# A change to a kernel

A Trainium2 kernel in Tile. Each change is traced through the code before it is run; then its result is given, and at the end why.

## The inputs

From the reference program:

~~~python
kernel_name = 'mk_conv_attn_hybrid_d4_conv_nhwc96_4543e3'
~~~

The reference program's inputs, by name, type and shape:

~~~text
x: float32 [4, 64, 64, 96]
L0_conv_in_proj_w: float32 [384, 96]
L0_conv_conv_w: float32 [192, 1, 3, 3]
L0_conv_conv_b: float32 [192]
L0_conv_x_proj_w: float32 [4, 38, 192]
L0_conv_dt_w: float32 [4, 192, 6]
L0_conv_dt_b: float32 [4, 192]
L0_conv_A_logs: float32 [768, 16]
L0_conv_Ds: float32 [768]
L0_conv_ln_w: float32 [192]
L0_conv_ln_b: float32 [192]
L0_conv_out_proj_w: float32 [96, 192]
L1_conv_in_proj_w: float32 [384, 96]
L1_conv_conv_w: float32 [192, 1, 3, 3]
L1_conv_conv_b: float32 [192]
L1_conv_x_proj_weight: float32 [4, 38, 192]
L1_conv_dt_projs_weight: float32 [4, 192, 6]
L1_conv_dt_projs_bias: float32 [4, 192]
L1_conv_A_logs: float32 [768, 16]
L1_conv_Ds: float32 [768]
L1_conv_ln_gamma: float32 [192]
L1_conv_ln_beta: float32 [192]
L1_conv_out_proj_w: float32 [96, 192]
L2_attn_Wqkv: float32 [96, 288]
L2_attn_bqkv: float32 [288]
L2_attn_Wff: float32 [96, 96]
L2_attn_bff: float32 [96]
L2_ffn_W1: float32 [384, 96]
L2_ffn_b1: float32 [384]
L2_ffn_W2: float32 [96, 384]
L2_ffn_b2: float32 [96]
L3_attn_Wqkv: float32 [96, 288]
L3_attn_bqkv: float32 [288]
L3_attn_Wff: float32 [96, 96]
L3_attn_bff: float32 [96]
L3_ffn_W1: float32 [384, 96]
L3_ffn_b1: float32 [384]
L3_ffn_W2: float32 [96, 384]
L3_ffn_b2: float32 [96]
~~~

## The kernel

This version passes the check below. Parts that the changes do not touch are left out, as marked.

~~~python
from contextlib import ExitStack
import concourse.bass as bass
import concourse.tile as tile
from concourse import mybir
from concourse.masks import make_identity
from concourse._compat import with_exitstack
F32 = mybir.dt.float32
F16 = mybir.dt.float16
BF16 = mybir.dt.bfloat16
F8 = mybir.dt.float8e5
AF = mybir.ActivationFunctionType
ALU = mybir.AluOpType
C = 96
D = 192
N = 16
R = 6
K = 4
HW = 64
L = HW * HW
T = 512
NT = L // T
TB = 1024
NTB = L // TB
J = 3
NG = 2
GN = N // NG
MANUAL = {mybir.EngineType.PE, mybir.EngineType.DVE, mybir.EngineType.Activation, mybir.EngineType.Pool}
POOL_N = (1, 4, 7, 10, 13)
@with_exitstack
def kernel_body(ctx: ExitStack, tc: tile.TileContext, ins, out, layers=(0, 1, 2, 3)):
    nc = tc.nc
    NB = out.shape[0]
    wp = ctx.enter_context(tc.tile_pool(name="wp", bufs=1))
    sp = ctx.enter_context(tc.tile_pool(name="sp", bufs=1))
    ps = ctx.enter_context(tc.tile_pool(name="ps", bufs=1, space=bass.MemoryType.PSUM))
    dr = ctx.enter_context(tc.tile_pool(name="dr", bufs=1, space=bass.MemoryType.DRAM))
    def st(shape, dtype, tag, bufs, name=None):
        return sp.tile(shape, dtype, tag=tag, name=name or tag, bufs=bufs)
    def psB():
        return ps.tile([128, TB], F32, tag="psB", name="psB", bufs=2)
    def psY():
        return ps.tile([128, TB], F32, tag="psY", name="psY", bufs=1)
    def psM(shape):
        return ps.tile(shape, F32, tag="psM", name="psM", bufs=2)
    def rep(shape, name):
        return st(shape, F32, "rep", 11, name)
    def flow(shape, name, dtype=F32):
        return st(shape, dtype, "flow", 6, name)
    def part(shape, name):
        return st(shape, F32, "part", 4, name)
    def wide(shape, name):
        return st(shape, F32, "wide", 4, name)
    def thin(shape, name):
        return st(shape, F32, "thin", 3, name)
    def small(shape, name, dtype=F32):
        return st(shape, dtype, name, 2, name)
    ident = wp.tile([128, 128], F32, tag="ident", name="ident")
    make_identity(nc, ident)
    mhalf = wp.tile([128, 32], F32, tag="mhalf", name="mhalf")
    nc.vector.memset(mhalf, -0.5)
    gmat = wp.tile([C, C], F32, tag="gmat", name="gmat")
    nc.sync.dma_start(gmat, ins["c_gmat"])
    hmask = wp.tile([C, C], F32, tag="hmask", name="hmask")
# ... lines 64 to 68 left out
    sel = wp.tile([96, N, 128], BF16, tag="sel", name="sel")
    for i in range(2):
        for h in range(2):
            nc.vector.tensor_copy(
                sel[:, i::2, 64 * h : 64 * h + 64],
                m32[0:96, N * i + h : N * i + N : 2].unsqueeze(2).broadcast_to([96, N // 2, 64]),
            )
    fold = wp.tile([128, 64], F32, tag="fold", name="fold")
    nc.vector.tensor_add(fold, ident[:, 0:64], ident[:, 64:128])
    minus = wp.tile([96, 2 * N], BF16, tag="minus", name="minus")
    nc.vector.tensor_scalar_mul(minus, m32[0:96], -1.0)
    def per_channel(name, cols, src, tag):
        t = wp.tile([128, J, cols], F32, tag=tag, name=tag)
        for i in range(2):
            nc.sync.dma_start(t[64 * i : 64 * i + 64], src.rearrange("(j c) k -> c j k", c=64))
        return t
    def scan_weights(li):
        p = f"L{li}_"
        a = wp.tile([128, K, J, N // 2], F32, tag=p + "a", name=p + "a")
# ... lines 88 to 97 left out
    W = {li: scan_weights(li) for li in layers if li < 2}
# ... lines 99 to 101 left out
        wf = w["wf"] = st([C, 9, D], F32, "wf", 1)
# ... lines 103 to 109 left out
    def tail_weights(li):
        p = f"L{li}_"
        lnw, lnb, ds = (per_channel(n, m, ins[p + n], p + n) for n, m in (("lnw", 1), ("lnb", 1), ("ds", K)))
        ow = st([128, J, C], F32, "w1", 1, "ow")
        dsum = small([128, J, 1], "dsum")
        dg = st([128, J, 128], F32, "dg", 1)
        for i in range(2):
            nc.sync.dma_start(ow[64 * i : 64 * i + 64], ins[p + "ow"].rearrange("(j c) o -> c j o", c=64))
        nc.vector.reduce_sum(dsum, ds, axis=mybir.AxisListType.X)
        for j in range(J):
            nc.vector.tensor_scalar_mul(dg[:, j, :], ident, dsum[:, j, :])
        return {"ow": ow, "lnw": lnw, "lnb": lnb, "dg": dg}
    def mlp_weights():
        at = [li for li in layers if li >= 2]
        n = len(at)
        ff = st([C + 1, n, C], F32, "w1", 1, "ff")
        w1 = st([C, n, 4 * C], F8, "wz", 1, "w1q")
        w2 = st([128, n, 3, C], F8, "dg", 1, "w2q")
        b1f = small([128, n, 3], "b1f")
        b2f = st([128, n, C], F32, "dtw", 1, "b2f")
        def quantized(q, src, shape):
            t = wide(shape, "wq")
            nc.sync.dma_start(t, src)
            nc.vector.tensor_copy(q, t, saturate=False)
        qkv = st([C + 1, n, 3 * C], F32, "wf", 1, "qkv")
        for a, li in enumerate(at):
            p = f"L{li}_"
            for t, name in ((qkv, "qkv"), (ff, "ff")):
                nc.sync.dma_start(t[0:C, a], ins[p + "w" + name])
                nc.sync.dma_start(t[C : C + 1, a], ins[p + "b" + name])
            quantized(w1[:, a], ins[p + "w1"], [C, 4 * C])
            quantized(w2[:, a], ins[p + "w2"].rearrange("(m p) c -> p m c", p=128), [128, 3, C])
            b1 = small([128, 3], "b1q", F8)
            quantized(b1, ins[p + "b1"], [128, 3])
            nc.vector.tensor_copy(b1f[:, a], b1)
            b2 = small([128, C], "b2q", F8)
            quantized(b2, ins[p + "b2"].partition_broadcast(128), [128, C])
            nc.vector.tensor_copy(b2f[:, a], b2)
        return {li: {"qkv": qkv[:, a], "ff": ff[:, a], "w1": w1[:, a], "w2": w2[:, a], "b1f": b1f[:, a], "b2f": b2f[:, a]}
                for a, li in enumerate(at)}
    def rsqrt(var, n, m, eps):
        t = small([n, m], f"rs{m}")
        nc.vector.tensor_scalar_add(t, var, eps)
        r = small([n, m], f"rstd{m}")
        nc.gpsimd.tensor_tensor(r, t, mhalf[0:n, 0:m], ALU.pow)
        return r
    MORE = 2
    eps = wp.tile([128, 1], F32, tag="eps", name="eps")
    nc.vector.memset(eps, 1e-5)
    def conv_pieces(w, xin, xc, zg, done):
        norms = []
        for i in range(2):
# ... lines 162 to 192 left out
        rows = T // HW
# ... lines 194 to 210 left out
        for t in range(NT):
# ... lines 212 to 216 left out
            for j in range(J):
# ... lines 218 to 240 left out
                if j == J - 1:
                    done[0] += 1
                yield False
    def tail_pieces(w, units, y, xc, zg, xin, xout, wide=wide, thin=thin, psM=psM):
        U = 256
        for t in units:
            while t * U >= flushed(y):
                yield False
            tt = slice(t * U, (t + 1) * U)
# ... lines 250 to 260 left out
            tot, nmean, dev = (small([128, 4], n) for n in ("ytot", "ynm", "ydev"))
            def statistics(q, pt):
                for i in range(2):
                    c = slice(2 * q + i, 2 * q + i + 1)
# ... lines 265 to 280 left out
                    nc.tensor.matmul(o, xu[:, j, tok], w["dg"][:, j, :], start=False, stop=True)
# ... lines 282 to 294 left out
            def normalize(q):
                for i in range(2):
                    c = 2 * q + i
                    nc.scalar.activation(
                        yn[:, q, :, i, :], yt[:, q, i], AF.Identity, bias=nb[:, c : c + 1], scale=rstd[:, c : c + 1]
                    )
            normalize(0)
            yield False
            for q in range(2):
# ... lines 304 to 317 left out
                if q == 0:
                    normalize(1)
                yield True
                xo = thin([C, 2, 128], "xn")
                pos = [None, None]
                for i in range(2):
                    half = slice(64 * i, 64 * i + 64)
                    po = pos[i] = psM([C, 128])
                    nc.tensor.matmul(po, ident[0:C, 0:C], xr[:, i, tok], start=True, stop=False)
                    for j in range(J):
                        nc.tensor.matmul(po, w["ow"][half, j, :], gt[half, j, :], start=False, stop=(j == J - 1))
                yield True
                for i in range(2):
                    nc.scalar.copy(xo[:, i, :], pos[i])
                    nc.sync.dma_start(xout[i][:, at], xo[:, i, :])
    def pieces(li, k, t):
        if li == 0:
            if k in (0, 2):
                tt = t if k == 0 else NTB - 1 - t
                img = lambda v: v[:, tt * TB : (tt + 1) * TB]
                view = lambda v: v if k == 0 else v[:, ::-1]
                return img, [(view, lambda o: o)], lambda py, v: [
                    (py[:, s * T : (s + 1) * T], view(v)[:, s * T : (s + 1) * T]) for s in range(2)
                ]
            cols = TB // HW
            tt = t if k == 1 else NTB - 1 - t
            img = lambda v: v.rearrange("p (h w) -> p h w", w=HW)[:, :, tt * cols : (tt + 1) * cols]
            def view(v):
                v = v.rearrange("p h w -> p w h")
                return v if k == 1 else v[:, ::-1, ::-1]
            return img, [(view, lambda o: o.rearrange("p (w h) -> p w h", h=HW))], lambda py, v: [
                (py[:, s * T : (s + 1) * T], view(v)[:, s * cols // 2 : (s + 1) * cols // 2]) for s in range(2)
            ]
        img = lambda v: v[:, t * TB : (t + 1) * TB]
        if k == 0:
            return img, [(lambda v: v, lambda o: o)], None
        s = 1 << k
        n = TB // (s * HW)
        def by_row(r):
            return (
                lambda v: v.rearrange("p (a i b j) -> p i a b j", i=s, j=s, b=HW // s)[:, r],
                lambda o: o.rearrange("p (a b i j) -> p i a b j", i=s, j=s, b=HW // s)[:, r],
            )
        def by_band(a):
            return (
                lambda v: v.rearrange("p (a i b j) -> p a b i j", i=s, j=s, b=HW // s)[:, a],
                lambda o: o.rearrange("p (a b i j) -> p a b i j", i=s, j=s, b=HW // s)[:, a],
            )
        def resumed(py, v):
            v = v.rearrange("p (a i b j) -> p a b i j", i=s, j=s, b=HW // s)
            return [(py[:, a * TB // n : (a + 1) * TB // n], v[:, a]) for a in range(n)]
        return img, [by_row(r) for r in range(s)] if s < n else [by_band(a) for a in range(n)], resumed
    def imaged(li, k, v):
        return v.rearrange("p (h w) -> p h w", h=HW) if li == 0 and k in (1, 3) else v
    def prepare(ph, k, t):
        li = phases[ph][0]
        img, views, resumed = pieces(li, k, t)
        p = {"views": views, "img": img, "resumed": resumed, "dus": [None] * J, "deltas": [None] * J}
        xs, deltas = [], []
# ... lines 377 to 379 left out
        def weights():
            if t == 0:
                xp = st([128, J, 76], F32, "xp", 1)
                nc.sync.dma_start(xp, ins[f"L{li}_xp"][k])
                dtw = st([76, J, 128], F32, "dtw", 1)
                nc.sync.dma_start(dtw[64:76], ins[f"L{li}_dtw"][k])
                order[0] = (xp, dtw)
# ... lines 387 to 394 left out
        def permute(j):
            xs.append(st([128, TB], F32, "xs", 3))
            for src, dst in views:
                nc.scalar.copy(dst(xs[j]), src(raws[j]))
        def project(s, j):
            if j == 0:
                pps.append(psM([76, T]))
            nc.tensor.matmul(
                pps[s], order[0][0][:, j, :], xs[j][:, halves[s]], start=(j == 0), stop=(j == J - 1)
            )
        def rows(s):
            if s == 0:
                p["parts"] = st([96, TB], BF16, "spB", 2)
                p["bc"] = dr.tile([4 * N, TB], F32, tag="bc", name="bc", bufs=2)
            rests.append(thin([76, T], "proj"))
            nc.scalar.copy(rests[s], pps[s])
            nc.sync.dma_start(p["bc"][:, halves[s]], rests[s][0 : 4 * N])
        def cut(s, q):
            of = taken.pop(s) if q else pps[s][0 : 2 * N]
            nc.scalar.copy(p["parts"][32 * q : 32 * q + 32, halves[s]], of)
        def take(s, q):
            of = taken[s] = psM([2 * N, T])
            part = slice(0, 32 * q + 32)
            nc.tensor.matmul(of, ident[0 : 2 * N, 0 : 2 * N], rests[s][0 : 2 * N], start=True, stop=False)
            nc.tensor.matmul(of, minus[part], p["parts"][part, halves[s]], start=False, stop=True)
        def steps(s, j):
            pds.append(psM([128, T]))
            nc.tensor.matmul(
                pds[-1], order[0][1][64:76, j, :], rests[s][64:76], start=True, stop=True
            )
        def biased(s, j):
            if s == 0:
                deltas.append(st([128, TB], F32, "delta", 3))
            nc.scalar.activation(
                deltas[j][:, halves[s]], pds[J * s + j], AF.Identity, bias=W[li]["dtb"][:, j, k : k + 1]
            )
        def softplus():
            for j in range(J):
                nc.scalar.activation(deltas[j], deltas[j], AF.Softplus)
        def inputs(j):
            nc.gpsimd.tensor_mul(xs[j], deltas[j], xs[j])
        def twice(key, j, i, h):
            if i == 0 and h == 0:
                p[key][j] = [st([128, TB], F32, "dup", 12, key[:-1]) for _ in range(2)]
            of = (deltas if key == "deltas" else xs)[j]
            nc.sync.dma_start(p[key][j][i][64 * h : 64 * h + 64], of[64 * i : 64 * i + 64])
        plan = {}
        def at(place, what, *arg):
            plan.setdefault(place, []).append((what, *arg))
# ... lines 444 to 469 left out
    def rows_of(at, g):
        first = (at * NG + g) * J * GN
        out = []
        for n in range(g * GN, (g + 1) * GN):
            for v in (0, 1):
                if v or n in POOL_N:
                    out.append((first + n - g * GN - (7 if v else 9), at, v, n))
        return sorted(out)
    def spread(task):
        _, at, v, n = task
        r = reps[at, v, n] = rep([128, TB], "crep" if v else "brep")
        row = 2 * N * v + N * (n % 2) + n - n % 2
        for h in range(2):
            nc.sync.dma_start(r[64 * h : 64 * h + 64], made[at]["bc"][row + h].partition_broadcast(64))
    def begin(i):
        at, g, j, n = tiles[i]
# ... lines 486 to 493 left out
        at, g, j, n = tiles[i]
# ... lines 495 to 500 left out
    def decays(i, out):
        at, g, j, n = tiles[i]
        ph, k, t = blocks[at]
        nc.scalar.activation(
            out, made[at]["deltas"][j][n % 2], AF.Exp, scale=W[phases[ph][0]]["a"][:, k, j, n // 2 : n // 2 + 1]
        )
    def product(i):
        at, g, j, n = tiles[i]
        if n not in POOL_N:
            nc.vector.tensor_mul(scanned[i][0], scanned[i][0], made[at]["dus"][j][n % 2])
    def scan(i):
        at, g, j, n = tiles[i]
# ... lines 513 to 523 left out
    def weigh(i):
        at, g, j, n = tiles[i]
        f = scanned[i][1]
        nc.gpsimd.tensor_mul(f[:, 0:TB], f[:, 1:], reps[at, 1, n])
    def recall(i):
        at, g, j, n = tiles[i]
        ph, k, t = blocks[at]
        if k:
            sums[at, j] = imaged(phases[ph][0], k, part([128, TB], "yold"))
            nc.sync.dma_start(sums[at, j], made[at]["img"](yd[ph][:, j, :]))
    def resume(i):
        at, g, j, n = tiles[i]
        py = sums[at, g, j] = psY()
        if g == 0 and blocks[at][1] == 0:
            return
        old = sums.pop((at, j))
        if g == 0:
            parts = made[at]["resumed"](py, old)
        else:
            parts = [(py[:, s * T : (s + 1) * T], old[:, s * T : (s + 1) * T]) for s in range(2)]
        banks = len(parts) * T // TB
        for m, (o, v) in enumerate(parts):
            nc.tensor.matmul(o, ident, v, start=(m % banks == 0), stop=False)
    def gather(i):
        at, g, j, n = tiles[i]
        py = sums[at, g, j]
        two = [scanned.pop(e)[1] for e in (i - 1, i)]
        fresh = g == 0 and blocks[at][1] == 0 and n == 1
# ... lines 552 to 558 left out
    def flush(i):
        at, g, j, n = tiles[i]
        ph, k, t = blocks[at]
        py = sums.pop((at, g, j))
        if g < NG - 1:
            sums[at, j] = part([128, TB], "ysum")
            nc.scalar.copy(sums[at, j], py)
            return
        yb = imaged(phases[ph][0], k, part([128, TB], "ynew"))
        for src, dst in made[at]["views"]:
            nc.scalar.copy(src(yb), dst(py))
        nc.sync.dma_start(made[at]["img"](yd[ph][:, j, :]), yb)
    def token_norm(xt):
        mv = small([128, 32, 2], "tmv")
        for q in range(32):
            ts = small([128, 6], "tst")
            nc.vector.bn_stats(ts, xt[q // 8][:, q % 8, :])
            nc.vector.bn_aggr(mv[:, q, :], ts)
        return mv, rsqrt(mv[:, :, 1], 128, 32, 1e-5)
    def normed_block(xt, t, mv, rstd):
        pn = psB()[0:C, 0:T]
        for q in range(4):
            a = 4 * t + q
            tn = thin([128, C], "tn")
            nc.vector.tensor_scalar(
                tn, xt[t // 2][:, a % 8, :], mv[:, a, 0:1], rstd[:, a : a + 1], ALU.subtract, ALU.mult
            )
            nc.tensor.transpose(pn[:, q * 128 : (q + 1) * 128], tn, ident)
        return pn
    def attention(li, xt):
        w = W[li]
        mv, rstd = token_norm(xt)
        tnT = [st([C + 1, TB], F32, "dup", 12, "tnT") for _ in range(NTB)]
        for tn in tnT:
            nc.gpsimd.memset(tn[C : C + 1, :], 1.0)
        pkv = psY()[0:C, 0:C]
        for t in range(NT):
            pn = normed_block(xt, t, mv, rstd)
            tn = tnT[t // 2][:, t % 2 * T : t % 2 * T + T]
            nc.scalar.copy(tn[0:C], pn)
            for q in range(4):
                a = 4 * t + q
                pk = psM([128, 2 * C])
                nc.tensor.matmul(pk, tn[:, q * 128 : (q + 1) * 128], w["qkv"][:, C:], start=True, stop=True)
                kv = flow([128, 2 * C], "kv")
                nc.scalar.copy(kv, pk)
                nc.tensor.matmul(pkv, kv[:, 0:C], kv[:, C:], start=(a == 0), stop=(a == 31))
        kvm = thin([C, C], "kvm")
        nc.vector.tensor_mul(kvm, pkv, hmask)
        for t in range(NT):
            pq = psB()[0:C, 0:T]
            nc.tensor.matmul(pq, w["qkv"][:, 0:C], tnT[t // 2][:, t % 2 * T : t % 2 * T + T], start=True, stop=True)
            qT = flow([C, T], "qT")
            nc.scalar.copy(qT, pq)
            pv = psM([C, T])
            nc.tensor.matmul(pv, kvm, qT, start=True, stop=True)
            yT = flow([C + 1, T], "yT")
            nc.gpsimd.memset(yT[C : C + 1, :], 1.0)
            nc.scalar.copy(yT[0:C, :], pv)
            po = psM([128, 4, 128])
            for q in range(4):
                nc.tensor.matmul(po[:, q, 0:C], yT[:, q * 128 : (q + 1) * 128], w["ff"], start=True, stop=True)
            xb = xt[t // 2][:, t % 2 * 4 : t % 2 * 4 + 4, :]
            nc.vector.tensor_add(xb, po[:, :, 0:C], xb)
    def feed_forward(li, xt):
        w = W[li]
        mv, rstd = token_norm(xt)
        for t in range(NT):
            pn = normed_block(xt, t, mv, rstd)
            tq = st([C, T], F8, "delta", 3, "tq")
            nc.vector.tensor_copy(tq, pn, saturate=False)
            hq = st([128, 3, T], F8, "delta", 3, "hq")
            for m in range(3):
                ph = psM([128, T])
                nc.tensor.matmul(ph, w["w1"][:, m * 128 : (m + 1) * 128], tq, start=True, stop=True)
                h16 = flow([128, T], "h16", F16)
                nc.scalar.copy(h16, ph)
                r16 = flow([128, T], "r16", F16)
                nc.vector.tensor_scalar(r16, h16, w["b1f"][:, m : m + 1], 0.0, ALU.add, ALU.max)
                nc.vector.tensor_copy(hq[:, m, :], r16, saturate=False)
            po = psY()[:, 0:T].rearrange("p (q c) -> p q c", c=128)
            for q in range(4):
                for m in range(3):
                    nc.tensor.matmul(
                        po[:, q, 0:C], hq[:, m, q * 128 : (q + 1) * 128], w["w2"][:, m, :],
                        start=(m == 0), stop=(m == 2),
                    )
            o16 = st([128, 4, C], F16, "xs", 3, "o16")
            nc.scalar.copy(o16, po[:, :, 0:C])
            ob = st([128, 4, C], F16, "xs", 3, "ob")
            nc.vector.tensor_add(ob, o16, w["b2f"].unsqueeze(1).broadcast_to([128, 4, C]))
            xb = xt[t // 2][:, t % 2 * 4 : t % 2 * 4 + 4, :]
            nc.vector.tensor_add(xb, ob, xb)
    pairs = NB // 2
    phases = [(li, pair) for li in (0, 1) if li in layers for pair in range(pairs)]
    xcd, zgd, yd = (
        [dr.tile([128, J, L], F32, tag=f"{n}{ph}", name=f"{n}{ph}") for ph in range(len(phases))]
        for n in ("xcd", "zgd", "yd")
    )
    xd = {(li, b): dr.tile([C, L], F32, tag=f"xd{li}{b}", name=f"xd{li}{b}") for li in (0, 1) for b in range(NB)}
    xof = {b: ins["x"][b] for b in range(NB)}
    xins = []
    for li, pair in phases:
        two = (2 * pair, 2 * pair + 1)
        xins.append([xof[b] for b in two])
        xof.update({b: xd[li, b] for b in two})
    done = [[0] for _ in phases]
    cw, tw = {}, {}
    def conv(ph):
        li = phases[ph][0]
        if li not in cw:
            cw[li] = conv_weights(li)
        yield from conv_pieces(cw[li], xins[ph], xcd[ph], zgd[ph], done[ph])
    def flushed(y):
        return L if y is not yd[-1] else max(0, (now[0] - 8) // per - (len(blocks) - NTB)) * TB
    def tail(ph, units=range(L // 256), **slots):
        li, pair = phases[ph]
        if li not in tw:
            tw[li] = tail_weights(li)
        yield from tail_pieces(
            tw[li], units, yd[ph], xcd[ph], zgd[ph], xins[ph], [xd[li, 2 * pair + i] for i in range(2)], **slots
        )
    def behind(ph):
        if ph == 0:
            yield from convs[0]
        if ph + 1 < len(phases) and ph == 0:
            yield from conv(1)
        if ph > 0:
            yield from tail(ph - 1)
            if ph + 1 < len(phases):
                yield from conv(ph + 1)
        if ph + 1 == len(phases):
            yield from tail(ph, range(rest))
    blocks = [(ph, k, t) for ph in range(len(phases)) for k in range(K) for t in range(NTB)]
    tiles = [(at, g, j, n) for at in range(len(blocks)) for g in range(NG) for j in range(J)
             for n in range(g * GN, (g + 1) * GN)]
    per = NG * J * GN
    made, reps, sums, states, scanned, order = {}, {}, {}, {}, {}, [None]
    end = len(tiles)
    now, rest = [0], (L - TB) // 256
    with tc.manual_schedule(engines=MANUAL):
# ... lines 700 to 706 left out
        aside, holds, todo = None, False, {}
        def advance():
            nonlocal aside, holds
            holds = next(aside, None) if aside is not None else None
            if holds is None:
                aside = None
        rows = [row for at in range(len(blocks)) for g in range(NG) for row in rows_of(at, g)]
# ... lines 714 to 764 left out
        while aside is not None:
            advance()
    count = [0]
    def bank(shape):
        count[0] += 1
        if count[0] % 2:
            return psM(shape)
        b = psB()[0 : shape[0], 0:T]
        if len(shape) == 2:
            return b[:, 0 : shape[1]]
        return b[:, 0 : shape[1] * shape[2]].rearrange("p (a b) -> p a b", b=shape[2])
    for _ in tail(len(phases) - 1, range(rest, L // 256), wide=rep, thin=flow, psM=bank):
        pass
    W.update(mlp_weights())
    for b in range(NB):
        xt = [st([128, 8, C], F32, "dup", 12, "xt") for _ in range(NTB)]
        for t in range(NT):
            xb = rep([C, T], "xb")
            nc.sync.dma_start(xb, xof[b][:, t * T : (t + 1) * T])
            pt = psM([128, 4, 128])
            for q in range(4):
                nc.tensor.transpose(pt[:, q, 0:C], xb[:, q * 128 : (q + 1) * 128], ident[0:C, 0:C])
            nc.scalar.copy(xt[t // 2][:, t % 2 * 4 : t % 2 * 4 + 4, :], pt[:, :, 0:C])
        for li in (2, 3):
            if li in layers:
                attention(li, xt)
                feed_forward(li, xt)
        for t in range(NTB):
            nc.sync.dma_start(out[b, t * TB : (t + 1) * TB].rearrange("(a p) c -> p a c", p=128), xt[t])
def lay_out(inputs):
    import numpy as np
    a = {}
    x = np.asarray(inputs["x"])
    a["x"] = x.transpose(0, 3, 1, 2).reshape(x.shape[0], C, L)
    names = {
        0: ("x_proj_w", "dt_w", "dt_b", "ln_w", "ln_b"),
        1: ("x_proj_weight", "dt_projs_weight", "dt_projs_bias", "ln_gamma", "ln_beta"),
    }
    for li, (xp, dtw, dtb, lnw, lnb) in names.items():
        g = {k: np.asarray(inputs[f"L{li}_conv_{k}"]) for k in
             ("in_proj_w", "conv_w", "conv_b", xp, dtw, dtb, "A_logs", "Ds", lnw, lnb, "out_proj_w")}
        p = f"L{li}_"
        a[p + "win"] = g["in_proj_w"].T
        a[p + "cw"] = g["conv_w"].reshape(D, 9).T
        a[p + "cb"] = g["conv_b"].reshape(D, 1)
        px, pd = g[xp].reshape(K, R + 2 * N, J, 64), g[dtw].reshape(K, J, 64, R)
        both = np.zeros((K, 128, J, 76), np.float32)
        back = np.zeros((K, 12, J, 128), np.float32)
        for i in range(2):
            half = slice(64 * i, 64 * i + 64)
            both[:, half, :, 16 * i : 16 * i + 16] = px[:, R : R + N].transpose(0, 3, 2, 1)
            both[:, half, :, 32 + 16 * i : 48 + 16 * i] = px[:, R + N :].transpose(0, 3, 2, 1)
            both[:, half, :, 64 + R * i : 64 + R * (i + 1)] = px[:, :R].transpose(0, 3, 2, 1)
            back[:, R * i : R * (i + 1), :, half] = pd.transpose(0, 3, 1, 2)
        a[p + "xp"], a[p + "dtw"] = both, back
        a[p + "dtb"] = g[dtb].T
        a[p + "alog"] = g["A_logs"].reshape(K, D, N)
        a[p + "ds"] = g["Ds"].reshape(K, D).T
        a[p + "lnw"] = g[lnw].reshape(D, 1)
        a[p + "lnb"] = g[lnb].reshape(D, 1)
        a[p + "ow"] = g["out_proj_w"].T
    for li in (2, 3):
        p, q = f"L{li}_", f"L{li}_attn_"
        a[p + "wqkv"] = np.asarray(inputs[q + "Wqkv"])
        a[p + "bqkv"] = np.asarray(inputs[q + "bqkv"]).reshape(1, 3 * C)
        a[p + "wff"] = np.asarray(inputs[q + "Wff"])
        a[p + "bff"] = np.asarray(inputs[q + "bff"]).reshape(1, C)
        q = f"L{li}_ffn_"
        a[p + "w1"] = np.asarray(inputs[q + "W1"]).T
        a[p + "b1"] = np.asarray(inputs[q + "b1"]).reshape(3, 128).T
        a[p + "w2"] = np.asarray(inputs[q + "W2"]).T
        a[p + "b2"] = np.asarray(inputs[q + "b2"])
    a["c_gmat"] = np.kron(np.eye(C // 3), np.full((3, 3), 1.0 / 3.0)).astype(np.float32)
    a["c_hmask"] = np.kron(np.eye(C // 16), np.full((16, 16), 0.25)).astype(np.float32)
    return {k: np.ascontiguousarray(v) for k, v in a.items()}
def build(a, layers=(0, 1, 2, 3)):
    import concourse.bacc as bacc
    import numpy as np
    nc = bacc.Bacc("TRN2", target_bir_lowering=False, num_devices=1)
    arrays = {f"in_{k}": v for k, v in a.items()}
    aps = {
        k: nc.dram_tensor(f"in_{k}", v.shape, mybir.dt.from_np(v.dtype), kind="ExternalInput").ap()
        for k, v in a.items()
    }
    out = nc.dram_tensor("out_0", (a["x"].shape[0], L, C), F32, kind="ExternalOutput").ap()
    with tile.TileContext(nc) as tc:
        kernel_body(tc, aps, out, layers=layers)
    return nc, arrays
def kernel(**inputs):
    from concourse.bass_utils import run_bass_kernel_spmd as run
    a = lay_out(inputs)
    nc, arrays = build(a)
    r = run(nc, [arrays], core_ids=[0])
    return r.results[0]["out_0"].reshape(a["x"].shape[0], HW, HW, C)
~~~

## The check

Each version is built for the chip and then run in the instruction-level simulator with its race detector on. The run must end, and the outputs must be finite and agree with the reference within bounds. A version can fail by a data race, a semaphore race, a deadlock, NaN or inf, wrong values, a read of memory that it has not written, or a refusal by the build. The simulator fills memory that was never written with NaN and refuses most reads of bytes that still belong to an earlier tile. Tile gives a tile its slot at its first write; tiles of one tag take their slots in the order in which the code first writes them, while other ready work may be reordered; a deadlock over slots is found when the kernel is built. The race detector takes semaphore waits and drains, with what follows from them, as order. Queue order serves between TensorE's matmuls and transposes, except in the row-tile case below; on another engine it does not order a compute instruction's write after an earlier compute instruction's read, whatever the distance. It also counts as data races, when nothing orders them, two engines on one PSUM bank and 32-partition quadrant, reads included; two matmuls from different row tiles of one tiling mode into one bank and quadrant; and two Pool instructions in which different Q7 cores both read or both write the same 16 partitions, the cores being counted from each operand's start partition. A wait on an engine's compute instruction covers its earlier compute instructions. Most reads of SBUF or PSUM bytes last written under another tensor's name are refused, padding included.

## Change 1, to the kernel above

~~~diff
--- before.py
+++ after.py
@@ -73,6 +73,8 @@
                 sel[:, i::2, 64 * h : 64 * h + 64],
                 m32[0:96, N * i + h : N * i + N : 2].unsqueeze(2).broadcast_to([96, N // 2, 64]),
             )
+    ident8 = wp.tile([128, 128], F8, tag="ident8", name="ident8")
+    nc.vector.tensor_copy(ident8, ident, saturate=False)
     fold = wp.tile([128, 64], F32, tag="fold", name="fold")
     nc.vector.tensor_add(fold, ident[:, 0:64], ident[:, 64:128])
     minus = wp.tile([96, 2 * N], BF16, tag="minus", name="minus")
@@ -121,38 +123,35 @@
         return {"ow": ow, "lnw": lnw, "lnb": lnb, "dg": dg}
     def mlp_weights():
         at = [li for li in layers if li >= 2]
-        n = len(at)
-        ff = st([C + 1, n, C], F32, "w1", 1, "ff")
+        n = max(len(at), 1)
         w1 = st([C, n, 4 * C], F8, "wz", 1, "w1q")
-        w2 = st([128, n, 3, C], F8, "dg", 1, "w2q")
-        b1f = small([128, n, 3], "b1f")
-        b2f = st([128, n, C], F32, "dtw", 1, "b2f")
+        b1f = st([128, n, 3], F32, "b1f", 1)
+        held = st([128, n * (6 * C + 1) + n * 3 * C // 4], F32, "wf", 1, "pj")
+        pj = held[:, 0 : n * (6 * C + 1)].rearrange("p (n c) -> p n c", n=n)
+        w2 = held[:, n * (6 * C + 1) :].bitcast(F8).rearrange("p (n m c) -> p n m c", n=n, m=3)
         def quantized(q, src, shape):
             t = wide(shape, "wq")
             nc.sync.dma_start(t, src)
+            yield False
+            yield False
             nc.vector.tensor_copy(q, t, saturate=False)
-        qkv = st([C + 1, n, 3 * C], F32, "wf", 1, "qkv")
         for a, li in enumerate(at):
             p = f"L{li}_"
-            for t, name in ((qkv, "qkv"), (ff, "ff")):
-                nc.sync.dma_start(t[0:C, a], ins[p + "w" + name])
-                nc.sync.dma_start(t[C : C + 1, a], ins[p + "b" + name])
-            quantized(w1[:, a], ins[p + "w1"], [C, 4 * C])
-            quantized(w2[:, a], ins[p + "w2"].rearrange("(m p) c -> p m c", p=128), [128, 3, C])
+            nc.sync.dma_start(pj[0:C, a, 0 : 2 * C], ins[p + "wqkv"][:, C:])
+            nc.sync.dma_start(pj[C : C + 1, a, 0 : 2 * C], ins[p + "bqkv"][:, C:])
+            nc.sync.dma_start(pj[0 : C + 1, a, 2 * C : 3 * C + 1], ins[p + "wqt"])
+            nc.sync.dma_start(pj[0:C, a, 3 * C + 1 : 4 * C + 1], ins[p + "wff"])
+            nc.sync.dma_start(pj[C : C + 1, a, 4 * C + 1 : 5 * C + 1], ins[p + "bff"])
+            yield from quantized(w1[:, a], ins[p + "w1"], [C, 4 * C])
+            yield from quantized(w2[:, a], ins[p + "w2"].rearrange("(m p) c -> p m c", p=128), [128, 3, C])
             b1 = small([128, 3], "b1q", F8)
-            quantized(b1, ins[p + "b1"], [128, 3])
+            yield from quantized(b1, ins[p + "b1"], [128, 3])
             nc.vector.tensor_copy(b1f[:, a], b1)
             b2 = small([128, C], "b2q", F8)
-            quantized(b2, ins[p + "b2"].partition_broadcast(128), [128, C])
-            nc.vector.tensor_copy(b2f[:, a], b2)
-        return {li: {"qkv": qkv[:, a], "ff": ff[:, a], "w1": w1[:, a], "w2": w2[:, a], "b1f": b1f[:, a], "b2f": b2f[:, a]}
-                for a, li in enumerate(at)}
-    def rsqrt(var, n, m, eps):
-        t = small([n, m], f"rs{m}")
-        nc.vector.tensor_scalar_add(t, var, eps)
-        r = small([n, m], f"rstd{m}")
-        nc.gpsimd.tensor_tensor(r, t, mhalf[0:n, 0:m], ALU.pow)
-        return r
+            yield from quantized(b2, ins[p + "b2"].partition_broadcast(128), [128, C])
+            nc.vector.tensor_copy(pj[:, a, 5 * C + 1 :], b2)
+            W[li] = {"pj": pj[0 : C + 1, a], "w1": w1[:, a], "w2": w2[:, a], "b1f": b1f[:, a],
+                     "b2f": pj[:, a, 5 * C + 1 :]}
     MORE = 2
     eps = wp.tile([128, 1], F32, tag="eps", name="eps")
     nc.vector.memset(eps, 1e-5)
@@ -241,7 +240,7 @@
                 if j == J - 1:
                     done[0] += 1
                 yield False
-    def tail_pieces(w, units, y, xc, zg, xin, xout, wide=wide, thin=thin, psM=psM):
+    def tail_pieces(w, units, y, xc, zg, xin, xout, tokens, wide=wide, thin=thin, psM=psM):
         U = 256
         for t in units:
             while t * U >= flushed(y):
@@ -318,18 +317,25 @@
                 if q == 0:
                     normalize(1)
                 yield True
-                xo = thin([C, 2, 128], "xn")
+                xo = thin([128, 2, C] if tokens else [C, 2, 128], "xn")
                 pos = [None, None]
                 for i in range(2):
                     half = slice(64 * i, 64 * i + 64)
-                    po = pos[i] = psM([C, 128])
-                    nc.tensor.matmul(po, ident[0:C, 0:C], xr[:, i, tok], start=True, stop=False)
+                    po = pos[i] = psM([128, C] if tokens else [C, 128])
+                    if tokens:
+                        nc.tensor.matmul(po, xr[:, i, tok], ident[0:C, 0:C], start=True, stop=False)
+                    else:
+                        nc.tensor.matmul(po, ident[0:C, 0:C], xr[:, i, tok], start=True, stop=False)
                     for j in range(J):
-                        nc.tensor.matmul(po, w["ow"][half, j, :], gt[half, j, :], start=False, stop=(j == J - 1))
+                        g, o = gt[half, j, :], w["ow"][half, j, :]
+                        g, o = (g, o) if tokens else (o, g)
+                        nc.tensor.matmul(po, g, o, start=False, stop=(j == J - 1))
                 yield True
                 for i in range(2):
                     nc.scalar.copy(xo[:, i, :], pos[i])
-                    nc.sync.dma_start(xout[i][:, at], xo[:, i, :])
+                    nc.sync.dma_start(xout[i][at] if tokens else xout[i][:, at], xo[:, i, :])
+            if tokens:
+                ready[0] = t + 1
     def pieces(li, k, t):
         if li == 0:
             if k in (0, 2):
@@ -568,101 +574,202 @@
         for src, dst in made[at]["views"]:
             nc.scalar.copy(src(yb), dst(py))
         nc.sync.dma_start(made[at]["img"](yd[ph][:, j, :]), yb)
-    def token_norm(xt):
-        mv = small([128, 32, 2], "tmv")
-        for q in range(32):
-            ts = small([128, 6], "tst")
-            nc.vector.bn_stats(ts, xt[q // 8][:, q % 8, :])
-            nc.vector.bn_aggr(mv[:, q, :], ts)
-        return mv, rsqrt(mv[:, :, 1], 128, 32, 1e-5)
-    def normed_block(xt, t, mv, rstd):
-        pn = psB()[0:C, 0:T]
-        for q in range(4):
-            a = 4 * t + q
-            tn = thin([128, C], "tn")
-            nc.vector.tensor_scalar(
-                tn, xt[t // 2][:, a % 8, :], mv[:, a, 0:1], rstd[:, a : a + 1], ALU.subtract, ALU.mult
+    Q = TB // 128
+    class Step:
+        def __init__(self, engine, us, take=(), give=(), wait=(), mark=None, forks=()):
+            self.engine, self.us, self.take, self.give = engine, us, take, give
+            self.wait, self.mark, self.forks = wait, mark, forks
+    def run(threads, pools):
+        busy, marks = {}, {}
+        pools = {tag: [[0.0, slot] for slot in slots] for tag, slots in pools.items()}
+        state = [[0.0, order, thread, next(thread), {}] for order, thread in enumerate(threads)]
+        def start(s):
+            at, step = max(s[0], busy.get(s[3].engine, 0.0)), s[3]
+            for m in step.wait:
+                if m not in marks:
+                    return None
+                at = max(at, marks[m])
+            for tag in step.take:
+                if not pools[tag]:
+                    return None
+                at = max(at, min(free for free, _ in pools[tag]))
+            return at
+        while state:
+            at, _, s = min((a, s[1], s) for s in state if (a := start(s)) is not None)
+            step, got = s[3], []
+            for tag in step.take:
+                got.append(min(pools[tag], key=lambda slot: slot[0]))
+                pools[tag].remove(got[-1])
+                s[4][tag] = got[-1]
+            got = [slot[1] for slot in got]
+            s[0] = at + step.us + 0.15
+            if step.engine:
+                busy[step.engine] = at + step.us
+            for tag in step.give:
+                pools[tag].append([s[0], s[4].pop(tag)[1]])
+            if step.mark:
+                marks[step.mark] = s[0]
+            state += [[s[0], s[1] + (m + 1) / 100, f, next(f), {}] for m, f in enumerate(step.forks)]
+            try:
+                s[3] = s[2].send(got[0] if len(got) == 1 else got)
+            except StopIteration:
+                state.remove(s)
+    def normed(xt, ones):
+        yield Step("DVE", 3.1)
+        ts = small([128, Q, 2, 3], "tst")
+        for q in range(Q):
+            nc.vector.bn_stats(ts[:, q].rearrange("p h s -> p (h s)"), xt[:, q, :])
+        dif, tot, dev, rs, rstd, nb = (small([128, Q], n) for n in ("tdif", "ttot", "tdev", "trs", "trstd", "tnb"))
+        nc.vector.tensor_sub(dif, ts[:, :, 0, 1], ts[:, :, 1, 1])
+        nc.vector.tensor_add(tot, ts[:, :, 0, 1], ts[:, :, 1, 1])
+        nc.vector.tensor_add(dev, ts[:, :, 0, 2], ts[:, :, 1, 2])
+        nc.vector.scalar_tensor_tensor(dif, dif, C / 4, dif, ALU.mult, ALU.mult)
+        nc.vector.tensor_add(dev, dev, dif)
+        nc.vector.tensor_scalar(rs, dev, 1.0 / C, 1e-5, ALU.mult, ALU.add)
+        yield Step("POOL", 1.9)
+        nc.gpsimd.tensor_tensor(rstd, rs, mhalf[:, 0:Q], ALU.pow)
+        nc.gpsimd.tensor_mul(tot, tot, rstd)
+        to = yield Step("ACT", 3.9, take=("tn",) if ones else ("quants",))
+        tn = to if ones else to[:, 3, 0 : Q * C].rearrange("p (q c) -> p q c", c=C)
+        if ones:
+            nc.gpsimd.memset(tn[:, :, C : C + 1], 1.0)
+        nc.scalar.activation(nb, tot, AF.Copy, scale=-0.5)
+        for q in range(Q):
+            nc.scalar.activation(
+                tn[:, q, 0:C], xt[:, q, :], AF.Identity, bias=nb[:, q : q + 1], scale=rstd[:, q : q + 1],
+                **({} if ones else {"saturate": False})
             )
-            nc.tensor.transpose(pn[:, q * 128 : (q + 1) * 128], tn, ident)
-        return pn
-    def attention(li, xt):
-        w = W[li]
-        mv, rstd = token_norm(xt)
-        tnT = [st([C + 1, TB], F32, "dup", 12, "tnT") for _ in range(NTB)]
-        for tn in tnT:
-            nc.gpsimd.memset(tn[C : C + 1, :], 1.0)
-        pkv = psY()[0:C, 0:C]
-        for t in range(NT):
-            pn = normed_block(xt, t, mv, rstd)
-            tn = tnT[t // 2][:, t % 2 * T : t % 2 * T + T]
-            nc.scalar.copy(tn[0:C], pn)
+        pn = yield Step("PE", 2.9 if ones else 1.2, take=("psB",))
+        pn = pn[0 : C + ones]
+        for q in range(Q):
+            nc.tensor.matmul(
+                pn[:, q * 128 : (q + 1) * 128], tn[:, q, :], ident if ones else ident8, start=True, stop=True
+            )
+        return to, pn
+    def gram(b, li, t, xt, pg):
+        tn, pn = yield from normed(xt, 1)
+        tT = yield Step("ACT", 1.0, take=("tT",), give=("psB",))
+        nc.scalar.copy(tT, pn)
+        yield Step("PE", 2.2, take=("G",), give=("tn",))
+        for q in range(Q):
+            nc.tensor.matmul(pg, tn[:, q, :], tn[:, q, :], start=(q == 0), stop=(q == Q - 1))
+        yield Step("DVE", 0.3, give=("G",), mark=("gram", b, li, t))
+        if (b, li) not in grams:
+            grams[b, li] = st([C + 1, C + 1], F32, "gram", 4)
+            nc.vector.tensor_copy(grams[b, li], pg)
+        else:
+            nc.vector.tensor_add(grams[b, li], pg, grams[b, li])
+        return tT
+    def attention(b, pg):
+        for li in ends:
+            pj, g = W[li]["pj"], None
+            wk, wv = (pj[:, c * C : (c + 1) * C] for c in (0, 1))
+            wq, wo, out = pj[:, 2 * C : 3 * C + 1], pj[0:C, 3 * C + 1 : 4 * C + 1], pj[:, 4 * C + 1 :]
+            def product(rows, lhsT, rhs):
+                nc.tensor.matmul(pg[0:rows, 0:C], lhsT, rhs, start=True, stop=True)
+                return pg[0:rows, 0:C]
+            yield Step("PE", 0.4, take=("G",), wait=[("gram", b, li, t) for t in range(NTB)])
+            p = product(C + 1, grams[b, li], wk)
+            yield Step("ACT", 0.3)
+            gk = small([C + 1, C], "gm")
+            nc.scalar.copy(gk, p)
+            yield Step("PE", 0.4)
+            p = product(C, wv, gk)
+            yield Step("DVE", 0.3)
+            vk = small([C + 1, C], "gm")[0:C]
+            nc.vector.tensor_mul(vk, p, hmask)
+            yield Step("PE", 0.4)
+            p = product(C, vk, wo)
+            yield Step("ACT", 0.3)
+            nc.scalar.copy(out[0:C, 0:C], p)
+            yield Step("PE", 0.4)
+            p = product(C + 1, wq, out[:, 0:C])
+            yield Step("ACT", 0.3, give=("G",), mark=("mm", b, li))
+            grams[b, li] = st([C + 1, C], F32, "mm", 4)
+            nc.scalar.copy(grams[b, li], p)
+    def attended(b, li, xt, tT):
+        tag, n = ("psB", Q) if b < NB - 2 else ("psM", Q // 2)
+        yield Step(None, 0.0, wait=(("mm", b, li),))
+        for a in range(0, Q, n):
+            po = yield Step("PE", 0.28 * n, take=(tag,), give=("tT",) if a + n == Q else ())
+            po = (po if n == Q else late(po)).rearrange("p (q c) -> p q c", c=128)
+            for q in range(n):
+                o = (a + q) * 128
+                nc.tensor.matmul(po[:, q, 0:C], tT[:, o : o + 128], grams[b, li], start=True, stop=True)
+            yield Step("DVE", 1.0 if n == Q else 0.6, give=(tag,))
+            nc.vector.tensor_add(xt[:, a : a + n, :], po[:, :, 0:C], xt[:, a : a + n, :])
+    def feed_forward(key, w, xt):
+        quants, pn = yield from normed(xt, 0)
+        yield Step("DVE", 1.25, give=("psB",))
+        tq, hq = quants[0:C, 0], quants[:, 1:]
+        nc.vector.tensor_copy(tq, pn, saturate=False)
+        def hidden(m):
+            ph = yield Step("PE", 0.7, take=("psB",))
+            for h in range(2):
+                hh = slice(h * T, (h + 1) * T)
+                nc.tensor.matmul(ph[:, hh], w["w1"][:, m * 128 : (m + 1) * 128], tq[:, hh], start=True, stop=True)
+            h16 = yield Step("ACT", 1.0, take=("h16",), give=("psB",))
+            nc.scalar.copy(h16, ph)
+            yield Step("POOL", 1.2)
+            nc.gpsimd.tensor_scalar(h16, h16, w["b1f"][:, m : m + 1], 0.0, ALU.add, ALU.max)
+            yield Step("DVE", 0.75, give=("h16",), mark=("hq", *key, m))
+            nc.vector.tensor_copy(hq[:, m, :], h16, saturate=False)
+        def outer(h):
+            tag = "O" if key[0] < NB - 2 else "psM"
+            pz = yield Step("PE", 1.3, take=(tag,))
+            pz = (pz if tag == "O" else late(pz)).rearrange("p (q c) -> p q c", c=128)
             for q in range(4):
-                a = 4 * t + q
-                pk = psM([128, 2 * C])
-                nc.tensor.matmul(pk, tn[:, q * 128 : (q + 1) * 128], w["qkv"][:, C:], start=True, stop=True)
-                kv = flow([128, 2 * C], "kv")
-                nc.scalar.copy(kv, pk)
-                nc.tensor.matmul(pkv, kv[:, 0:C], kv[:, C:], start=(a == 0), stop=(a == 31))
-        kvm = thin([C, C], "kvm")
-        nc.vector.tensor_mul(kvm, pkv, hmask)
-        for t in range(NT):
-            pq = psB()[0:C, 0:T]
-            nc.tensor.matmul(pq, w["qkv"][:, 0:C], tnT[t // 2][:, t % 2 * T : t % 2 * T + T], start=True, stop=True)
-            qT = flow([C, T], "qT")
-            nc.scalar.copy(qT, pq)
-            pv = psM([C, T])
-            nc.tensor.matmul(pv, kvm, qT, start=True, stop=True)
-            yT = flow([C + 1, T], "yT")
-            nc.gpsimd.memset(yT[C : C + 1, :], 1.0)
-            nc.scalar.copy(yT[0:C, :], pv)
-            po = psM([128, 4, 128])
-            for q in range(4):
-                nc.tensor.matmul(po[:, q, 0:C], yT[:, q * 128 : (q + 1) * 128], w["ff"], start=True, stop=True)
-            xb = xt[t // 2][:, t % 2 * 4 : t % 2 * 4 + 4, :]
-            nc.vector.tensor_add(xb, po[:, :, 0:C], xb)
-    def feed_forward(li, xt):
-        w = W[li]
-        mv, rstd = token_norm(xt)
-        for t in range(NT):
-            pn = normed_block(xt, t, mv, rstd)
-            tq = st([C, T], F8, "delta", 3, "tq")
-            nc.vector.tensor_copy(tq, pn, saturate=False)
-            hq = st([128, 3, T], F8, "delta", 3, "hq")
-            for m in range(3):
-                ph = psM([128, T])
-                nc.tensor.matmul(ph, w["w1"][:, m * 128 : (m + 1) * 128], tq, start=True, stop=True)
-                h16 = flow([128, T], "h16", F16)
-                nc.scalar.copy(h16, ph)
-                r16 = flow([128, T], "r16", F16)
-                nc.vector.tensor_scalar(r16, h16, w["b1f"][:, m : m + 1], 0.0, ALU.add, ALU.max)
-                nc.vector.tensor_copy(hq[:, m, :], r16, saturate=False)
-            po = psY()[:, 0:T].rearrange("p (q c) -> p q c", c=128)
-            for q in range(4):
+                a = 4 * h + q
                 for m in range(3):
                     nc.tensor.matmul(
-                        po[:, q, 0:C], hq[:, m, q * 128 : (q + 1) * 128], w["w2"][:, m, :],
+                        pz[:, q, 0:C], hq[:, m, a * 128 : (a + 1) * 128], w["w2"][:, m, :],
                         start=(m == 0), stop=(m == 2),
                     )
-            o16 = st([128, 4, C], F16, "xs", 3, "o16")
-            nc.scalar.copy(o16, po[:, :, 0:C])
-            ob = st([128, 4, C], F16, "xs", 3, "ob")
-            nc.vector.tensor_add(ob, o16, w["b2f"].unsqueeze(1).broadcast_to([128, 4, C]))
-            xb = xt[t // 2][:, t % 2 * 4 : t % 2 * 4 + 4, :]
-            nc.vector.tensor_add(xb, ob, xb)
+            o16 = yield Step("ACT", 0.5, take=("o16",), give=(tag,), mark=("o", *key, h))
+            nc.scalar.copy(o16, pz[:, :, 0:C])
+            yield Step("POOL", 0.95)
+            nc.gpsimd.tensor_add(o16, o16, w["b2f"].unsqueeze(1).broadcast_to([128, 4, C]))
+            yield Step("DVE", 0.6, give=("o16",), mark=("x", *key, h))
+            xb = xt[:, 4 * h : 4 * h + 4, :]
+            nc.vector.tensor_add(xb, o16, xb)
+        yield Step(None, 0.0, forks=[hidden(m) for m in range(3)])
+        yield Step(None, 0.0, wait=[("hq", *key, m) for m in range(3)], forks=[outer(h) for h in range(2)])
+        yield Step(None, 0.0, give=("quants",), wait=[("o", *key, h) for h in range(2)])
+        yield Step(None, 0.0, wait=[("x", *key, h) for h in range(2)])
+    def quarter(b, t, pg):
+        fresh = [("tail", 4 * t + 3)] if b >= NB - 2 else []
+        xt = yield Step(None, 4.0, take=("xt",), wait=fresh)
+        nc.sync.dma_start(xt, xtd[b][t * TB : (t + 1) * TB].rearrange("(a p) c -> p a c", p=128))
+        for m, li in enumerate(ends):
+            if m == 0:
+                tT = yield from gram(b, li, t, xt, pg)
+            yield from attended(b, li, xt, tT)
+            yield from feed_forward((b, li, t), W[li], xt)
+            if m + 1 < len(ends):
+                tT = yield from gram(b, ends[m + 1], t, xt, pg)
+        yield Step(None, 3.0, give=("xt",))
+        nc.sync.dma_start(out[b, t * TB : (t + 1) * TB].rearrange("(a p) c -> p a c", p=128), xt)
+    def late(m, banks={}):
+        if m not in banks:
+            banks[m] = psM([128, T])
+        return banks[m]
+    ends, grams = [li for li in layers if li >= 2], {}
     pairs = NB // 2
+    last = max(li for li in layers if li < 2)
     phases = [(li, pair) for li in (0, 1) if li in layers for pair in range(pairs)]
     xcd, zgd, yd = (
         [dr.tile([128, J, L], F32, tag=f"{n}{ph}", name=f"{n}{ph}") for ph in range(len(phases))]
         for n in ("xcd", "zgd", "yd")
     )
     xd = {(li, b): dr.tile([C, L], F32, tag=f"xd{li}{b}", name=f"xd{li}{b}") for li in (0, 1) for b in range(NB)}
+    xtd = [dr.tile([L, C], F32, tag=f"xtd{b}", name=f"xtd{b}") for b in range(NB)]
     xof = {b: ins["x"][b] for b in range(NB)}
     xins = []
     for li, pair in phases:
         two = (2 * pair, 2 * pair + 1)
         xins.append([xof[b] for b in two])
         xof.update({b: xd[li, b] for b in two})
-    done = [[0] for _ in phases]
+    done, ready = [[0] for _ in phases], [0]
     cw, tw = {}, {}
     def conv(ph):
         li = phases[ph][0]
@@ -676,7 +783,8 @@
         if li not in tw:
             tw[li] = tail_weights(li)
         yield from tail_pieces(
-            tw[li], units, yd[ph], xcd[ph], zgd[ph], xins[ph], [xd[li, 2 * pair + i] for i in range(2)], **slots
+            tw[li], units, yd[ph], xcd[ph], zgd[ph], xins[ph],
+            [xtd[2 * pair + i] if li == last else xd[li, 2 * pair + i] for i in range(2)], li == last, **slots
         )
     def behind(ph):
         if ph == 0:
@@ -688,6 +796,7 @@
             if ph + 1 < len(phases):
                 yield from conv(ph + 1)
         if ph + 1 == len(phases):
+            yield from mlp_weights()
             yield from tail(ph, range(rest))
     blocks = [(ph, k, t) for ph in range(len(phases)) for k in range(K) for t in range(NTB)]
     tiles = [(at, g, j, n) for at in range(len(blocks)) for g in range(NG) for j in range(J)
@@ -762,35 +871,34 @@
             if 0 <= i - 2 < end and tiles[i - 2][3] % GN == 0:
                 resume(i - 2)
         now[0] = end + per
-        while aside is not None:
-            advance()
-    count = [0]
-    def bank(shape):
-        count[0] += 1
-        if count[0] % 2:
-            return psM(shape)
-        b = psB()[0 : shape[0], 0:T]
-        if len(shape) == 2:
-            return b[:, 0 : shape[1]]
-        return b[:, 0 : shape[1] * shape[2]].rearrange("p (a b) -> p a b", b=shape[2])
-    for _ in tail(len(phases) - 1, range(rest, L // 256), wide=rep, thin=flow, psM=bank):
-        pass
-    W.update(mlp_weights())
-    for b in range(NB):
-        xt = [st([128, 8, C], F32, "dup", 12, "xt") for _ in range(NTB)]
-        for t in range(NT):
-            xb = rep([C, T], "xb")
-            nc.sync.dma_start(xb, xof[b][:, t * T : (t + 1) * T])
-            pt = psM([128, 4, 128])
-            for q in range(4):
-                nc.tensor.transpose(pt[:, q, 0:C], xb[:, q * 128 : (q + 1) * 128], ident[0:C, 0:C])
-            nc.scalar.copy(xt[t // 2][:, t % 2 * 4 : t % 2 * 4 + 4, :], pt[:, :, 0:C])
-        for li in (2, 3):
-            if li in layers:
-                attention(li, xt)
-                feed_forward(li, xt)
-        for t in range(NTB):
-            nc.sync.dma_start(out[b, t * TB : (t + 1) * TB].rearrange("(a p) c -> p a c", p=128), xt[t])
+        def remaining():
+            nonlocal aside
+            t = 0
+            while t < L // 256:
+                while t < ready[0]:
+                    yield Step(None, 5.0 * (t + 1 == ready[0]), mark=("tail", t))
+                    t += 1
+                yield Step(None, 0.9)
+                if aside is None:
+                    aside = tail(len(phases) - 1, range(rest, L // 256))
+                advance()
+        bank = psY()
+        pg = bank[0 : C + 1, 0 : C + 1]
+        def several(n, shape, dtype, tag, bufs, name):
+            return [st(shape, dtype, tag, bufs, name) for _ in range(n)]
+        pools = {
+            "xt": several(12, [128, Q, C], F32, "dup", 12, "xt") + several(4, [128, Q, C], F32, "part", 4, "xt"),
+            "tT": several(11, [C + 1, TB], F32, "rep", 11, "tT") + several(5, [C + 1, TB], F32, "flow", 6, "tT"),
+            "tn": several(3, [128, Q, C + 1], F32, "delta", 3, "tn"),
+            "quants": several(3, [128, 4, TB], F8, "xs", 3, "quants") + several(1, [128, 4, TB], F8, "flow", 6, "quants"),
+            "h16": several(2, [128, TB], F16, "spB", 2, "h16"),
+            "o16": several(2, [128, 4, C], F16, "o16", 2, "o16"),
+            "psB": [psB(), psB()], "psM": [0, 1], "G": [None], "O": [bank[:, T:]],
+        }
+        threads = [remaining()]
+        for b in range(NB):
+            threads += [quarter(b, t, pg) for t in range(NTB)] + [attention(b, pg)]
+        run(threads, pools)
 def lay_out(inputs):
     import numpy as np
     a = {}
@@ -826,6 +934,10 @@
     for li in (2, 3):
         p, q = f"L{li}_", f"L{li}_attn_"
         a[p + "wqkv"] = np.asarray(inputs[q + "Wqkv"])
+        a[p + "wqt"] = np.zeros((C + 1, C + 1), np.float32)
+        a[p + "wqt"][:C, :C] = a[p + "wqkv"][:, :C].T
+        a[p + "wqt"][:C, C] = np.asarray(inputs[q + "bqkv"])[:C]
+        a[p + "wqt"][C, C] = 1.0
         a[p + "bqkv"] = np.asarray(inputs[q + "bqkv"]).reshape(1, 3 * C)
         a[p + "wff"] = np.asarray(inputs[q + "Wff"])
         a[p + "bff"] = np.asarray(inputs[q + "bff"]).reshape(1, C)
~~~

### Trace

1. Hunks in order.
- `ident8`: an F8 identity in `wp`.
- `mlp_weights` becomes a generator. It uses tags "wz", "wf", "b1f" and "wide", with one tile `held` viewed as `pj` and `w2`.
- `rsqrt` is removed.
- `tail_pieces` gets `tokens`, writes `xtd` and sets `ready`.
- The attention and MLP code is replaced by `Step`, `run`, `normed`, `gram`, `attention`, `attended`, `feed_forward`, `quarter` and `late`.
- `behind` runs the weights before the last tail.
- The end builds `pools` over tags dup, part, rep, flow, delta, xs, spB, o16 and the PSUM tags.
- `lay_out` adds `wqt`.

2. `held`, with n = 2: 1154 + 144 = 1298 fp32, or 5192 bytes, against 6912 for the old `wf` [C, 9, D]. The `w2` view has 144·4 = 576 F8 values = 2·3·96. In `pj`, columns 0:192 hold k and v, 192:289 `wqt`, 289:385 `wff`, 385:481 the `out` block with `bff` in row 96, and 481:577 b2. Rows 0:96 of `out` are written by `nc.scalar.copy(out[0:C, 0:C], p)` before `product(C + 1, wq, out[:, 0:C])` reads them. No gap.

3. Is the algebra right? The first product gives G·Wk, the second VᵀK, which is masked by a symmetric mask. The third gives (masked KᵀV)·Wff. `wqt` transposed is [[Wq, 0], [bq, 1]], so the last is [Wq·M; bq·M + bff]. `tT` has a ones row, from the ones column of `tn`. The variance is (M1+M2)/96 + dif²/4, which `C / 4` then `1.0 / C` gives. Values agree.

4. Tail in token layout: lhsT `xr[:, i, tok]` is [96, 128] and rhs is the 96×96 identity, giving [128, 96]. `gt[half]` with `ow[half]` gives the same shape. `xout[i][at]` takes 128 rows of `[L, C]`. The middle of `tail_pieces` is left out.

5. PSUM: psB 2×2 banks, psY 2 banks, psM 2 banks, 8 in all. `pg` is in psY's first bank and `bank[:, T:]` is the second. `late` takes psM tiles only after ("mm", b, li) of the last pair, which follows all four grams, the last of which waits for ("tail", 15). By then the tail has traced its last psM use. No conflict over psM.

6. Pool sizes: `quants` is 4·1024 = 4096 bytes, as `xs`. `tn` is 8·97·4 = 3104 under delta's 4096. `h16` is 2048, as spB. `xt` is 3072 under 4096. F8 matmuls have both operands F8 and fp32 PSUM output. These operands are legal.

7. Are the small tiles safe? `normed` makes `dif, tot, dev, rs, rstd, nb` by `small`, two slots per tag, and no `Step` pool guards them. `tot` is first written in the DVE step. Its last read is `nc.scalar.activation(nb, tot, ...)`, in an ACT step that must first take "tn" (3 slots). The DVE steps of other quarters are not held back by that. The engine orders are fixed by `manual_schedule(engines=MANUAL)`, so `run`'s times decide.

8. Take four images, which the 16 `xt` tiles and the 4 gram slots suggest. Quarters q0..q7 of b = 0, 1 have no `fresh` wait and all reach DVE at 4.15. DVE statistics start at: q0 4.15, q1 7.25, q2 10.35, q3 13.45, q4 16.55, q5 19.65.
- ACT: q0 9.45, q1 13.35 to 17.25. The tT copy of q0 is at 17.25, q2 at 18.25 to 22.15, the tT copy of q1 at 22.15, q3 at 23.15.
- PE: q0 transposes 13.5, q1 17.4 to 20.3. The gram of q0 is at 20.3 to 22.5, q2 transposes 22.5 to 25.4, the gram of q1 is at 25.4 to 27.6.

9. DVE continues: the gram step of q0 is ready at 22.65 and starts at 22.75. It ties with q6, and the lower order wins. Then q6 runs 23.05 to 26.15. At 26.15 q7 is ready; the gram step of q1 is ready only at 27.75. So the DVE order is q6 statistics, q7 statistics, then the gram read of q1.

10. What does the `tot` write of q7 need? Two slots: q5 and q6 hold them, since q7 is the eighth and neither has passed its ACT step. That read is traced only once its ACT step has taken a `tn` tile. Tiles 1 to 3 go to q0, q1, q2; q3 reuses that of q0, q4 that of q1. The next taker, q5 or q6, needs the tile of q2, whose last read is the gram matmul of q2. That matmul writes `pg`, with `start=(q == 0)`, after the DVE read of q1's sum in `pg`. That read stands behind the statistics of q7 on the DVE queue.

11. The chain likely closes: q7 `tot` write on DVE → ACT read of q5, behind what is traced before it on ACT → something behind q7 on DVE; of the two reads only that of q6, behind the `tn` writes of q5, waits for the PE gram of q2 and so for the DVE gram of q1. `manual_schedule` keeps the traced order on DVE, so the gram read cannot pass. `remaining()` uses engine None and does not shift these times. Earlier trips, such as q4 waiting for the ACT read of q2, do not close a cycle: that read needs only the third free `tn` tile.

12. Gram and mm slots: at most one gram per image is open, so four suffice. Forked steps give back only what they took. Marks are set in the iteration that traces the code. `ready` may hold 16 from the previous pair's tail, but unit 0 of the last tail resets it to 1 before the end if it has run; the pacing lines are left out.

13. Weighing: data, shapes, banks and algebra show no fault. The unguarded two-slot `tot` (and `rs`, `rstd` beside it) against three `tn` tiles and one `G` likely gives a cycle over slots with eight quarters starting together, which the build would find. With only two images fewer quarters start at once and the cycle may not arise; that is the main doubt. The forecast is a deadlock found at build.

Verdict before the run: it deadlocks (chance of passing: 36 in 100).

### Result

The version deadlocked.

~~~text
DeadlockException: Deadlock detected!
Tile xr_54160 (needed by I-54161, InstDMACopy from kernel.py::257) is waiting for a slot of tag 'xr' (without tag= or offset=, a tile's tag is its name) of pool 'sp' (bufs=1); all of that tag's slots are held by xr_53760.
Tile zu_54156 (needed by I-54159, InstDMACopy from kernel.py::254) is waiting for a slot of tag 'wide' of pool 'sp' (bufs=4); all of that tag's slots are held by xu_54154, yu_53753, yu_54153, zu_53756.
Tile ttot_54004 (needed by I-54010, InstTensorTensor from kernel.py::624) is waiting for a slot of tag 'ttot' (without tag= or offset=, a tile's tag is its name) of pool 'sp' (bufs=2); all of that tag's slots are held by ttot_53906, ttot_53958.
If the tiles on a line above must be live at the same time, raise bufs= for their tag or give some of them another tag.
  line 968, in kernel: nc, arrays = build(a)
  line 962, in build: with tile.TileContext(nc) as tc:
~~~

## Trying a fix

Steps 7, 10 and 11 found this: `ttot_54004` is the third `tot`, with `ttot_53906` and `ttot_53958` holding both slots (`bufs=2`). Two `stat` tokens held from the DVE step to the ACT step guard `tot`, `rs` and `rstd` without more SBUF; `xr` and `wide` likely wait downstream.

~~~diff
--- before.py
+++ after.py
@@ -616,5 +616,5 @@
                 state.remove(s)
     def normed(xt, ones):
-        yield Step("DVE", 3.1)
+        yield Step("DVE", 3.1, take=("stat",))
         ts = small([128, Q, 2, 3], "tst")
         for q in range(Q):
@@ -630,5 +630,5 @@
         nc.gpsimd.tensor_tensor(rstd, rs, mhalf[:, 0:Q], ALU.pow)
         nc.gpsimd.tensor_mul(tot, tot, rstd)
-        to = yield Step("ACT", 3.9, take=("tn",) if ones else ("quants",))
+        to = yield Step("ACT", 3.9, take=("tn",) if ones else ("quants",), give=("stat",))
         tn = to if ones else to[:, 3, 0 : Q * C].rearrange("p (q c) -> p q c", c=C)
         if ones:
@@ -894,5 +894,5 @@
             "h16": several(2, [128, TB], F16, "spB", 2, "h16"),
             "o16": several(2, [128, 4, C], F16, "o16", 2, "o16"),
-            "psB": [psB(), psB()], "psM": [0, 1], "G": [None], "O": [bank[:, T:]],
+            "psB": [psB(), psB()], "psM": [0, 1], "G": [None], "O": [bank[:, T:]], "stat": [0, 1],
         }
         threads = [remaining()]
~~~

A third `tot` is now traced only after the last read of one of the two before it, so no write stands ahead of the read that frees its slot. Holders of `tn` or `quants` never need `stat`, so `run` cannot stall on it. No memory is added. The main doubt is a second fault hidden by this one, in the left-out tail lines, in the pacing or in values. Chance of passing: 72 in 100.

The patched version passed the check.

The pass confirms that counting the statistics tiles closes the deadlock; the patched version was not run on a chip. The patch cures the fault for the check. It gives up overlap: at most two quarters may stand between their DVE statistics and the tracing of their ACT step. That `xr` and `wide` wait downstream rests partly on left-out tail lines; the run shows only that no separate mend was needed for them.

## Why change 1 failed

Tile keeps the first writes of one tag in code order, and `manual_schedule(engines=MANUAL)` keeps the traced order on each engine in `MANUAL`. On such an engine a first write that waits for a slot holds back what is traced after it. The build deadlocks when every read that could free a slot waits, directly or through other engines, for something behind that write. A read that is merely traced later on another engine is no fault, as step 11 says of q4. Before the change, `token_norm` and the loops that read its result were traced one call after another, so two slots from `small` sufficed.

On a chip. The build stops while the instructions are being ordered, so no program exists and nothing reaches a chip.

The trace in hindsight. The forecast was right. Steps 7 and 10 decided it: two-slot `tot`, ungated, against the `tn` pool. The exact chain of step 11, through q7, is not confirmed: the message names neither the quarters nor the gram. It also lists tail tiles in the stall, which the chain leaves out. Step 12's doubt about pacing, whether `ready` still holds 16, rests on left-out lines; the pass shows no failure from it. The patched version keeps two slots per statistics tag, so two suffice once `run` counts them; whether more slots alone would also have passed was not tried. The two-image doubt of step 13 is not tested separately.

To carry over. When a hand-made scheduler fixes engine order, check every rotating tile written in one step and read in a later one, not only the large ones. Its live copies must be counted by the scheduler's own pools or bounded in some other way, as those of `gk` and `vk` are by the single `G`; otherwise it must be shown that no wait for a slot closes a cycle.
